# A change to a kernel

A Trainium2 kernel in Tile. Each change is traced through the code before it is run; then its result is given, and at the end why.

## The inputs

From the reference program:

~~~python
kernel_name = 'mk_perceiver_d2_seqx_r2_9d626f'
~~~

The reference program's inputs, by name, type and shape:

~~~text
x: float32 [8, 64, 512]
ctx_1024: float32 [8, 1601, 512]
mask_BxS2_bk0: bool [8, 1601]
L0_xattn_wq: float32 [512, 512]
L0_xattn_bq: float32 [512]
L0_xattn_wk: float32 [512, 512]
L0_xattn_bk: float32 [512]
L0_xattn_wv: float32 [512, 512]
L0_xattn_bv: float32 [512]
L0_xattn_wo: float32 [512, 512]
L0_xattn_bo: float32 [512]
L0_attn_Wq: float32 [16, 32, 32]
L0_attn_Wp: float32 [512, 512]
L0_attn_bp: float32 [512]
L0_ffn_gate_w: float32 [64, 512]
L0_ffn_gate_bias: float32 [64]
L0_ffn_Wg: float32 [64, 352, 512]
L0_ffn_Wu: float32 [64, 352, 512]
L0_ffn_Wd: float32 [64, 512, 352]
L0_ffn_Sg: float32 [704, 512]
L0_ffn_Su: float32 [704, 512]
L0_ffn_Sd: float32 [512, 704]
L1_xattn_Wq: float32 [512, 512]
L1_xattn_bq: float32 [512]
L1_xattn_Wkv: float32 [512, 1024]
L1_xattn_bkv: float32 [1024]
L1_xattn_Wo: float32 [512, 512]
L1_xattn_bo: float32 [512]
L1_attn_Wq: float32 [512, 512]
L1_attn_Wk: float32 [512, 512]
L1_attn_Wv: float32 [512, 512]
L1_attn_Wo: float32 [512, 512]
L1_attn_bo: float32 [512]
L1_ffn_rhs: float32 [512, 512]
~~~

## The kernel

This version passes the check below. Parts that the changes do not touch are left out, as marked.

~~~python
import math
from contextlib import ExitStack
import concourse.bass as bass
import concourse.tile as tile
from concourse import bass_isa, mybir
from concourse.masks import make_identity
from concourse._compat import with_exitstack
F32 = mybir.dt.float32
F32R = mybir.dt.float32r
BF16 = mybir.dt.bfloat16
F16 = mybir.dt.float16
I32 = mybir.dt.int32
U8 = mybir.dt.uint8
AF = mybir.ActivationFunctionType
ALU = mybir.AluOpType
AX = mybir.AxisListType
P = 128
B, S, D = 8, 64, 512
S2 = 1601
KEYS = 1608
H, HD = 16, 32
NT = B * S // P
NC = D // P
E, I = 64, 352
I_CHUNKS = ((0, 128), (128, 128), (256, 96))
NG, GS, TOPK_GROUP, TOPK = 8, 8, 4, 8
MAX_TILES = B * S * TOPK // P + E - 1
TILE_GROUPS = (56, 64, 80, MAX_TILES)
ROUTED_SCALE = 2.5
NEG = -1.0e30
MAGIC = 12582912.0
LN_EPS = 1e-5
INV_SQRT_HD = 1.0 / math.sqrt(HD)
KEY_CHUNKS = tuple((k, 256) for k in range(0, 1280, 256)) + ((1280, KEYS - 1280),)
KEY_TILES = tuple((k, min(P, KEYS - k)) for k in range(0, KEYS, P))
SCORE_CHUNK = KEYS // 4
NKT = len(KEY_TILES)
# ... lines 38 to 40 left out
def perceiver(
    ctx: ExitStack,
    tc: tile.TileContext,
    x,
# ... lines 45 to 67 left out
):
    nc = tc.nc
    const = ctx.enter_context(tc.tile_pool(name="const", bufs=1))
    brow = ctx.enter_context(tc.tile_pool(name="brow", bufs=2))
    small = ctx.enter_context(tc.tile_pool(name="small", bufs=4))
    dram = ctx.enter_context(tc.tile_pool(name="dram", bufs=1, space=bass.MemoryType.DRAM))
    ps = ctx.enter_context(tc.tile_pool(name="ps", bufs=4, space=bass.MemoryType.PSUM))
    ps2 = ctx.enter_context(tc.tile_pool(name="ps2", bufs=2, space=bass.MemoryType.PSUM))
    def bank(name, shape=(P, 512)):
        return ps.tile(list(shape), F32, tag="mm", name=name)
    def two_banks(name):
        return ps2.tile([P, 2, 512], F32, tag="half", name=name)
    turn = [0]
    def evacuate(dst, src):
        turn[0] ^= 1
        if turn[0]:
            nc.vector.tensor_copy(dst, src)
        else:
            nc.scalar.copy(dst, src)
    xs = []
    for t in range(NT):
        xt = const.tile([P, D], F32, tag=f"x{t}", name=f"x{t}")
        nc.sync.dma_start(out=xt, in_=x[t * P : (t + 1) * P, :])
        xs.append(xt)
    biasT = const.tile([P, 4, NC], F32, tag="biasT", name="biasT")
    nc.sync.dma_start(out=biasT, in_=bias_t)
    ident = const.tile([P, P], F32, tag="ident", name="ident")
    make_identity(nc, ident)
    eps = const.tile([P, 1], F32, tag="eps", name="eps")
    nc.gpsimd.memset(eps, LN_EPS)
    causal = const.tile([P, S], F32, tag="causal", name="causal")
    upper = const.tile([P, S], F32, tag="upper", name="upper")
# ... lines 100 to 111 left out
    before = const.tile([P, NG, NG], F32, tag="before", name="before")
# ... lines 113 to 118 left out
        fill=0.0,
# ... lines 120 to 122 left out
    yT = const.tile([P, NC, NT * P], F32, tag="yT", name="yT")
    def attention_pools(stack, layer):
        wp = stack.enter_context(tc.tile_pool(name=f"weights{layer}", bufs=4))
        qp = stack.enter_context(tc.tile_pool(name=f"q{layer}", bufs=1))
        q = qp.tile([P, NC, B, 2, S], F32, tag="qbd", name=f"qbd{layer}")
        nc.gpsimd.memset(q.rearrange("p c b h q -> p (c b h q)"), 0.0)
        return wp, q
    o_dram = dram.tile([MAX_TILES, P, D], F32, name="o_dram")
    n_sure = TILE_GROUPS[0]
    def clear_slots():
        with tc.tile_pool(name="zeros", bufs=1) as zp:
            z = zp.tile([P, D], F32, tag="z", name="z")
            nc.gpsimd.memset(z, 0.0)
            nc.sync.dma_start(
                out=o_dram[n_sure:].rearrange("j p d -> p j d"),
                in_=z.unsqueeze(1).to_broadcast([P, MAX_TILES - n_sure, D]),
            )
    def load_w(src, name):
        t = wpool.tile([P, NC, D], F32, tag="w", name=name)
        nc.sync.dma_start(out=t, in_=src.rearrange("(c p) n -> p c n", p=P))
        return t
    def load_row(i, name):
        t = brow.tile([P, D], F32, tag="brow", name=name)
        nc.sync.dma_start(out=t, in_=bias_r[i : i + 1, :].partition_broadcast(P))
        return t
    def layernorm(name, row_pool=None, both=False):
        mv = small.tile([P, NT, 2], F32, tag="mv", name=f"mv_{name}")
        for t in range(NT):
            st = small.tile([P, nc.vector.BN_STATS_DIM], F32, tag="bnst", name=f"st_{name}{t}")
            nc.vector.bn_stats(st, xs[t])
            nc.vector.bn_aggr(mv[:, t, :], st)
        rstd = small.tile([P, NT], F32, tag="rstd", name=f"rstd_{name}")
        nc.scalar.activation(rstd, mv[:, :, 1], AF.Sqrt, bias=eps, scale=1.0)
        nc.vector.reciprocal(rstd, rstd)
        rows = []
        stack = ExitStack()
        ypool = row_pool or stack.enter_context(tc.tile_pool(name=f"y_{name}", bufs=2))
        for t in range(NT):
            y = ypool.tile(
                [P, D], F32, tag="y", name=f"y_{name}{t}", bufs=NT if row_pool else 2
            )
            nc.vector.tensor_scalar(
                y, xs[t], mv[:, t, 0:1], rstd[:, t : t + 1], ALU.subtract, ALU.mult
            )
            rows.append(y)
            if row_pool is None or both:
                pt = bank(f"yTp_{name}{t}", (P, NC, P))
                for c in range(NC):
                    nc.tensor.transpose(pt[:, c, :], y[:, c * P : (c + 1) * P], ident)
                evacuate(yT[:, :, t * P : (t + 1) * P], pt)
        stack.close()
        return rows
    def put_q(psum, c, bias):
        for i in range(4):
            r = slice(32 * i, 32 * i + 32)
            dst = qbd[r, c, :, i % 2, :]
            src = psum[r, :].rearrange("p (b q) -> p b q", b=B)
            if bias is None:
                evacuate(dst, src)
            elif i % 2:
                nc.vector.tensor_scalar(dst, src, bias[r, c : c + 1], None, ALU.add)
            else:
                nc.scalar.activation(dst, src, AF.Identity, bias=bias[r, c : c + 1], scale=1.0)
    def project_T(w, srcT, c, name):
        p = bank(name)
        for k in range(NC):
            nc.tensor.matmul(
                p,
                lhsT=w[:, k, c * P : (c + 1) * P],
                rhs=srcT[:, k, :],
                start=(k == 0),
                stop=(k == NC - 1),
            )
        return p
    def project(w, srcT, t, name):
        p = bank(name)
        for k in range(NC):
            nc.tensor.matmul(
                p,
                lhsT=srcT[:, k, t * P : (t + 1) * P],
                rhs=w[:, k, :],
                start=(k == 0),
                stop=(k == NC - 1),
            )
        return p
    def add_bias_to_x(row):
        for t in range(NT):
            nc.gpsimd.tensor_tensor(xs[t], xs[t], row, ALU.add)
    def short_attention(pool, kT, vs, scale, masked, w_out, name):
        for t in range(NT):
# ... lines 213 to 227 left out
            pr = pool.tile([P, 16, S], F32, tag="pr", name=f"pr_{name}{t}", bufs=2)
# ... lines 229 to 233 left out
            mx = small.tile([P, 16], F32, tag="mx", name=f"mx_{name}{t}")
# ... lines 235 to 239 left out
            sm = small.tile([P, 16], F32, tag="sm", name=f"sm_{name}{t}")
# ... lines 241 to 243 left out
            prT = pool.tile([P, 2, NC, P], F32, tag="prT", name=f"prT_{name}{t}", bufs=2)
# ... lines 245 to 266 left out
            oT = pool.tile([P, NC, P], F32, tag="oT", name=f"oT_{name}{t}", bufs=2)
# ... lines 268 to 274 left out
    with ExitStack() as stack:
        wpool, qbd = attention_pools(stack, 0)
        pool = stack.enter_context(tc.tile_pool(name="att0", bufs=1))
        w_k = load_w(w0k, "w0k")
        cT = pool.tile([P, NC, B * S], F32, tag="cT", name="cT")
# ... lines 280 to 289 left out
        kT = pool.tile([P, NC, B * S], F32, tag="kT", name="kT0", bufs=2)
# ... lines 291 to 295 left out
        vs = []
        for t in range(NT):
            p = project(w_v, cT, t, f"v0p{t}")
            v = pool.tile([P, D], F32, tag="v", name=f"v0_{t}", bufs=2 * NT)
# ... lines 300 to 307 left out
        w_q = wpool.tile([P, NC, P], F32, tag="bd", name="a0q", bufs=1)
# ... lines 309 to 317 left out
        kT = pool.tile([P, NC, B * S], F32, tag="kT", name="kT1", bufs=2)
# ... lines 319 to 323 left out
        vs = []
        for t in range(NT):
# ... lines 326 to 334 left out
            v = pool.tile([P, D], F32, tag="v", name=f"v1_{t}", bufs=2 * NT)
# ... lines 336 to 339 left out
    with tc.tile_pool(name="moe", bufs=2) as pool, tc.tile_pool(name="route", bufs=2) as rt:
        gate = pool.tile([P, NC, E], F32, tag="gate", name="gate", bufs=1)
        nc.sync.dma_start(out=gate, in_=gate_wT.rearrange("(c p) e -> p c e", p=P))
        gbias = pool.tile([P, E], F32, tag="gbias", name="gbias", bufs=1)
        nc.sync.dma_start(out=gbias, in_=gate_bias.partition_broadcast(P))
        def load_expert(e, name):
            at = bass.ds(e, 1)
            w = pool.tile([P, 2 * NC * I + 2 * D], F32, tag="we", name=f"we{name}", bufs=3)
            nc.sync.dma_start(out=w, in_=we0[at].rearrange("o p n -> (o p) n"))
            w2 = pool.tile([96, D], F32, tag="we2", name=f"we2{name}", bufs=3)
            nc.sync.dma_start(out=w2, in_=we1[at].rearrange("o p n -> (o p) n"))
            g = w[:, 0 : NC * I].rearrange("p (c n) -> p c n", c=NC)
            u = w[:, NC * I : 2 * NC * I].rearrange("p (c n) -> p c n", c=NC)
            d = [w[:, 2 * NC * I : 2 * NC * I + D], w[:, 2 * NC * I + D :], w2]
            return g, u, d
        shared = [load_expert(E + i, f"s{i}") for i in range(2)]
        rows = layernorm("n2", pool, True)
        y_dram = dram.tile([NT * P, D], F32, name="y_dram")
        for t in range(NT):
            nc.sync.dma_start(out=y_dram[t * P : (t + 1) * P, :], in_=rows[t])
        iota_r = pool.tile([P, P], F32, tag="iota_r", name="iota_r", bufs=1)
# ... lines 361 to 363 left out
        token = pool.tile([P, NT], F32, tag="token", name="token", bufs=1)
# ... lines 365 to 367 left out
        ones = pool.tile([P, P], F32, tag="ones", name="ones", bufs=1)
        nc.gpsimd.memset(ones, 1.0)
        earlier = pool.tile([P, P], F32, tag="earlier", name="earlier", bufs=1)
# ... lines 371 to 381 left out
        for t in range(NT):
# ... lines 383 to 391 left out
            scores = rt.tile([P, E], F32, tag="scores", name=f"scores{t}")
            nc.scalar.activation(scores, pl[:, 0:E], AF.Sigmoid)
            choice = rt.tile([P, NG, GS], F32, tag="choice", name=f"choice{t}")
            choice_f = choice.rearrange("p g j -> p (g j)")
            nc.vector.tensor_tensor(choice_f, scores, gbias, ALU.add)
            top = rt.tile([P, NG, 8], F32, tag="top", name=f"top{t}")
            for g in range(NG):
                nc.vector.max(top[:, g, :], choice[:, g, :])
            gsum = rt.tile([P, NG], F32, tag="gsum", name=f"gsum{t}")
# ... lines 401 to 403 left out
            better = rt.tile([P, NG, NG], F32, tag="better", name=f"better{t}")
            equal = rt.tile([P, NG, NG], F32, tag="equal", name=f"equal{t}")
# ... lines 406 to 409 left out
            gmask = rt.tile([P, NG], F32, tag="gmask", name=f"gmask{t}")
# ... lines 411 to 416 left out
            best = rt.tile([P, 8], F32, tag="best", name=f"best{t}")
            nc.vector.max(best, choice_f)
            rest = rt.tile([P, E], F32, tag="rest", name=f"rest{t}")
# ... lines 420 to 422 left out
            sel = pool.tile([P, E], F32, tag="sel", name=f"sel{t}", bufs=NT)
            nc.vector.tensor_tensor(sel, rest, choice_f, ALU.not_equal)
            rw = pool.tile([P, E], F32, tag="rw", name=f"rw{t}", bufs=NT)
            nc.vector.tensor_tensor(rw, sel, scores, ALU.mult)
            den = rt.tile([P, 1], F32, tag="den", name=f"den{t}")
# ... lines 428 to 438 left out
        begun = rt.tile([E, NT], F32, tag="begun", name="begun")
# ... lines 440 to 443 left out
        n_tiles = rt.tile([E, 1], F32, tag="n_tiles", name="n_tiles")
# ... lines 445 to 450 left out
        upto = rt.tile([E, 1], F32, tag="upto", name="upto")
        nc.vector.tensor_copy(upto, pe[0:E, 0:1])
        passed = pool.tile([E, MAX_TILES + 1], F32, tag="passed", name="passed", bufs=1)
# ... lines 454 to 461 left out
        meta = pool.tile([1, MAX_TILES + 1], I32, tag="meta", name="meta", bufs=1)
# ... lines 463 to 468 left out
        lead = rt.tile([E, P], F32, tag="lead", name="lead")
# ... lines 470 to 474 left out
        base = pool.tile([P, E], F32, tag="base", name="base", bufs=1)
        nc.vector.tensor_scalar(base, pb[:, 0:E], float(P), 1.0, ALU.mult, ALU.add)
        slot = pool.tile([P, NT, TOPK], I32, tag="slot", name="slot", bufs=1)
        share = pool.tile([P, NT, TOPK], F32, tag="share", name="share", bufs=1)
        ptab = bank("ptab")
        for t in range(NT):
# ... lines 481 to 489 left out
            key = rt.tile([P, E], F32, tag="key", name=f"key{t}")
            nc.vector.tensor_tensor(key, pp[:, 0:E], base, ALU.add)
            nc.vector.tensor_tensor(key, key, chosen[t], ALU.mult)
            s8 = rt.tile([P, TOPK], F32, tag="s8", name=f"s8_{t}")
            nc.vector.max(s8, key)
            match = pool.tile([P, TOPK, E], F32, tag="match", name=f"match{t}")
# ... lines 496 to 506 left out
            jr = rt.tile([P, 2, TOPK], I32, tag="jr", name=f"jr{t}")
            nc.vector.tensor_scalar(jr[:, 0, :], slot[:, t, :], 7, None, ALU.logical_shift_right)
            nc.vector.tensor_scalar(jr[:, 1, :], slot[:, t, :], P - 1, None, ALU.bitwise_and)
            jrf = rt.tile([P, 2, TOPK], F32, tag="jrf", name=f"jrf{t}")
            nc.vector.tensor_copy(jrf, jr)
            in_row = pool.tile([P, TOPK, P], F16, tag="in_row", name=f"in_row{t}")
# ... lines 513 to 518 left out
            in_tile = pool.tile([P, TOPK, MAX_TILES], F16, tag="in_tile", name=f"in_tile{t}")
# ... lines 520 to 534 left out
        table = pool.tile([P, MAX_TILES], I32, tag="table", name="table", bufs=1)
        nc.vector.tensor_copy(table, ptab[:, 0:MAX_TILES])
        acc = [two_banks(f"acc{i}") for i in range(2)]
        def up_shared(i, hT):
            wg, wu, _ = shared[i]
            for ic, (i0, n) in enumerate(I_CHUNKS):
# ... lines 541 to 551 left out
                sg = pool.tile([P, NT * P], F32, tag="sgs", name=f"sgs{i}_{ic}")
                nc.scalar.activation(sg[0:n, :], pg[0:n, :], AF.Silu)
                nc.vector.tensor_tensor(hT[0:n, ic, :], pu[0:n, :], sg[0:n, :], ALU.mult)
        def down_shared(i, hT):
            for t in range(NT):
                for ic, (_, n) in enumerate(I_CHUNKS):
                    nc.tensor.matmul(
                        acc[t // 2][:, t % 2, :],
                        lhsT=hT[0:n, ic, t * P : (t + 1) * P],
                        rhs=shared[i][2][ic][0:n, :],
                        start=(i == 0 and ic == 0),
                        stop=(i == 1 and ic == 2),
                    )
        hTs = []
        for i in range(2):
            hTs.append(pool.tile([P, 3, NT * P], F32, tag="hTs", name=f"hTs{i}"))
# ... lines 568 to 575 left out
        def fetch(j):
            e = nc.sync.value_load(meta[0:1, j : j + 1], min_val=0, max_val=E - 1)
            loaded[j] = load_expert(e, f"_{j}")
            xg = pool.tile([P, D], F32, tag="xg", name=f"xg{j}", bufs=4)
            nc.gpsimd.indirect_dma_start(
                out=xg,
                out_offset=None,
                in_=y_dram,
                in_offset=bass.IndirectOffsetOnAxis(ap=table[:, j : j + 1], axis=0),
            )
            xgs[j] = xg
        xTs = {}
        hs = {}
        def turn_x(j):
            pt = bank(f"xTp{j}", (P, NC, P))
            for c in range(NC):
                nc.tensor.transpose(pt[:, c, :], xgs[j][:, c * P : (c + 1) * P], ident)
            xTs[j] = pool.tile([P, NC, P], F32, tag="xT", name=f"xT{j}")
            nc.vector.tensor_copy(xTs[j], pt)
            del xgs[j]
        def up(j):
# ... lines 597 to 607 left out
            sg = pool.tile([P, I], F32, tag="sg", name=f"sg{j}")
            nc.scalar.activation(sg, gu[:, 0, 0:I], AF.Silu)
            h = pool.tile([P, I], F32, tag="h", name=f"h{j}")
# ... lines 611 to 613 left out
        def turn_h(j):
            pt = bank(f"hTp{j}", (P, 3, P))
            for ic, (i0, n) in enumerate(I_CHUNKS):
                nc.tensor.transpose(pt[0:n, ic, :], hs[j][:, i0 : i0 + n], ident)
            hT = pool.tile([P, 3, P], F32, tag="hT", name=f"hT{j}")
            nc.scalar.copy(hT[:, 0:2, :], pt[:, 0:2, :])
            nc.scalar.copy(hT[0:96, 2, :], pt[0:96, 2, :])
            hs[j] = hT
        def down(j):
# ... lines 623 to 631 left out
            o = pool.tile([P, D], F32, tag="o", name=f"o{j}", bufs=3)
            evacuate(o, po)
            nc.sync.dma_start(out=o_dram[j], in_=o)
            del hs[j], loaded[j]
        def tiles(j0, j1, ready):
            n = ready
            turn_x(j0)
# ... lines 639 to 653 left out
        with tc.manual_schedule(engines=in_order):
            fetch(0)
            tiles(0, TILE_GROUPS[0], 1)
        for j0, j1 in zip(TILE_GROUPS, TILE_GROUPS[1:]):
            with tc.If(count > j0), tc.manual_schedule(engines=in_order):
                fetch(j0)
                tiles(j0, j1, 1)
        for t in range(NT):
            for k in range(TOPK):
                og = pool.tile([P, D], F32, tag="og", name=f"og{t}_{k}", bufs=4)
                nc.gpsimd.indirect_dma_start(
                    out=og,
                    out_offset=None,
                    in_=o_dram.rearrange("j p d -> (j p) d"),
                    in_offset=bass.IndirectOffsetOnAxis(ap=slot[:, t, k : k + 1], axis=0),
                )
                nc.vector.scalar_tensor_tensor(
                    xs[t], og, share[:, t, k : k + 1], xs[t], ALU.mult, ALU.add
                )
    k_dram = dram.tile([B, NC, P, KEYS], F32, name="k_dram")
    v_dram = dram.tile([B, KEYS, D], F32, name="v_dram")
    with ExitStack() as stack:
        kv = stack.enter_context(tc.tile_pool(name="kv", bufs=2))
        pool = stack.enter_context(tc.tile_pool(name="att1", bufs=2))
        def split(dst_hi, dst_lo, src, low_engine):
            nc.scalar.copy(dst_hi, src)
            low_engine.tensor_tensor(dst_lo, src, dst_hi, ALU.subtract)
        w_parts = []
        for i in range(2):
            parts = [kv.tile([P, NC, D], F32R, tag=f"w{i}{h}", name=f"w1kv{i}{h}", bufs=1) for h in "hl"]
            for k in range(NC):
                raw = kv.tile([P, NC, 256], F32, tag="ctx", name=f"w1kv{i}_{k}", bufs=1)
                raw = raw.rearrange("p c n -> p (c n)")[:, 0:D]
                nc.sync.dma_start(out=raw, in_=w1kv[k * P : (k + 1) * P, i * D : (i + 1) * D])
                split(parts[0][:, k, :], parts[1][:, k, :], raw, nc.vector)
            w_parts.append(parts)
        (wk_hi, wk_lo), (wv_hi, wv_lo) = w_parts
        def project_chunk(b, i):
            k0, n = KEY_CHUNKS[i]
            raw, hi, lo = (
                kv.tile([P, NC, n], t, tag=f"ctx{g}", name=f"ctx{g}{b}_{i}", bufs=1 if g == "" else 2)
                for g, t in (("", F32), ("h", F32R), ("l", F32R))
            )
            nc.sync.dma_start(
                out=raw, in_=ctxT[b, :, k0 : k0 + n].rearrange("(c p) k -> p c k", p=P)
            )
            split(hi, lo, raw, nc.gpsimd)
            kst = kv.tile([P, NC, n], F32, tag="kst", name=f"kst{b}_{i}", bufs=1)
            for c in range(NC):
                p = bank(f"k{b}_{i}_{c}")
                cs = slice(c * P, c * P + P)
                for k in range(NC):
                    for m, (w, x_) in enumerate(((wk_hi, hi), (wk_hi, lo), (wk_lo, hi))):
                        nc.tensor.matmul(
                            p[:, 0:n],
                            lhsT=w[:, k, cs],
                            rhs=x_[:, k, :],
                            start=(k == 0 and m == 0),
                            stop=(k == NC - 1 and m == 2),
                        )
                nc.scalar.activation(
                    kst[:, c, :], p[:, 0:n], AF.Identity, bias=biasT[:, BT_BK1, c : c + 1], scale=1.0
                )
            nc.sync.dma_start(
                out=k_dram[b, :, :, k0 : k0 + n].rearrange("c p k -> p c k"), in_=kst
            )
            nt = (n + P - 1) // P
            vst = kv.tile([P, nt, D], F32, tag="vst", name=f"vst{b}_{i}", bufs=1)
            for j in range(nt):
                o = j * P
                rows = min(P, n - o)
                p = bank(f"v{b}_{i}_{j}")
                for k in range(NC):
                    for m, (x_, w) in enumerate(((hi, wv_hi), (hi, wv_lo), (lo, wv_hi))):
                        nc.tensor.matmul(
                            p[0:rows, :],
                            lhsT=x_[:, k, o : o + rows],
                            rhs=w[:, k, :],
                            start=(k == 0 and m == 0),
                            stop=(k == NC - 1 and m == 2),
                        )
                evacuate(vst[0:rows, j, :], p[0:rows, :])
            full = n // P
            nc.sync.dma_start(
                out=v_dram[b, k0 : k0 + full * P, :].rearrange("(j p) n -> p j n", p=P),
                in_=vst[:, 0:full, :],
            )
            if full < nt:
                nc.sync.dma_start(
                    out=v_dram[b, k0 + full * P : k0 + n, :], in_=vst[0 : n - full * P, full, :]
                )
        fold = pool.tile([P, 64], F32, tag="fold", name="fold", bufs=1)
        nc.vector.tensor_tensor(fold, ident[:, 0:64], ident[:, 64:P], ALU.add)
        q_hi, q_lo = [], []
        for i in range(2):
            h = pool.tile([P, 8, 2, S], F32R, tag=f"q_hi{i}", name=f"q_hi{i}", bufs=1)
            nc.gpsimd.memset(h.rearrange("p a h q -> p (a h q)").bitcast(F32), 0.0)
            l = pool.tile([P, NC, 2, S], F32R, tag=f"q_lo{i}", name=f"q_lo{i}", bufs=1)
            nc.gpsimd.memset(l.rearrange("p a h q -> p (a h q)").bitcast(F32), 0.0)
            q_hi.append(h)
            q_lo.append(l)
        qT = pool.tile([P, NC, B, S], F32, tag="qT", name="qT", bufs=1)
        bv = load_row(BR_BV1, "bv1")
        masks = {}
        units = {}
        def split_queries(b):
            h, l = q_hi[b % 2], q_lo[b % 2]
            for i in range(4):
                par, hh = i // 2, i % 2
                r = slice(32 * i, 32 * i + 32)
                o = (32 * i + 64) % P
                by_pair = h.rearrange("p (c t) h q -> p c t h q", t=2)[:, :, par, hh, :]
                src = qT[r, :, b, :]
                nc.vector.tensor_copy(by_pair[r], src)
                nc.vector.tensor_copy(by_pair[o : o + 32], src)
                nc.vector.tensor_tensor(l[r, :, hh, :], src, by_pair[r], ALU.subtract)
            m8 = pool.tile([P, KEYS], U8, tag="m8", name=f"m8_{b}", bufs=1)
            nc.sync.dma_start(out=m8, in_=mask[b : b + 1, :].partition_broadcast(P))
            mb = pool.tile([P, KEYS], BF16, tag="mb", name=f"mb_{b}")
            nc.gpsimd.tensor_scalar(mb, m8, NEG, 0.0, ALU.mult, ALU.add)
            masks[b] = mb
        def load_unit(b, c):
            kr = pool.tile([P, KEYS], F32, tag="kr", name=f"kr{b}_{c}", bufs=1)
            nc.sync.dma_start(out=kr, in_=k_dram[b, c])
            ks = []
            for par in range(2):
                k = pool.tile([P, KEYS], F32R, tag="ks", name=f"ks{b}_{c}_{par}", bufs=3)
                own = slice(64 * par, 64 * par + 64)
                other = slice(64 - 64 * par, P - 64 * par)
                nc.scalar.copy(k[own], kr[own])
                nc.vector.tensor_tensor(k[other], kr[own], k[own], ALU.subtract)
                ks.append(k)
            vr = pool.tile([P, NKT, 2, 64], F32, tag="vr", name=f"vr{b}_{c}", bufs=1)
            last = KEYS - (NKT - 1) * P
            cs = slice(c * P, c * P + P)
            nc.sync.dma_start(
                out=vr[:, 0 : NKT - 1].rearrange("p j a d -> p j (a d)"),
                in_=v_dram[b, 0 : (NKT - 1) * P, cs].rearrange("(j p) d -> p j d", p=P),
            )
            nc.sync.dma_start(
                out=vr[0:last, NKT - 1].rearrange("p a d -> p (a d)"),
                in_=v_dram[b, (NKT - 1) * P :, cs],
            )
            vs = []
            for par in range(2):
                v = pool.tile([P, NKT, 2, 64], F32R, tag="vs", name=f"vs{b}_{c}_{par}", bufs=3)
                for r, j in (
                    (slice(0, P), slice(0, NKT - 1)),
                    (slice(0, last), slice(NKT - 1, NKT)),
                ):
                    split(v[r, j, 0, :], v[r, j, 1, :], vr[r, j, par], nc.vector)
                vs.append(v)
            units[b, c] = ks, vs
        def scores_of(b, pair):
            c, par = pair // 2, pair % 2
            own = slice(64 * par, 64 * par + 64)
            k = units[b, c][0][par]
            s = pool.tile([P, KEYS], F32, tag="s", name=f"s{b}_{pair}")
            mx = small.tile([P, 2], F32, tag="mx2", name=f"mx{b}_{pair}")
            for half in range(2):
                sc = two_banks(f"sc{b}_{pair}_{half}")
                h0 = 2 * half * SCORE_CHUNK
                for q in range(2):
                    at = slice(h0 + q * SCORE_CHUNK, h0 + (q + 1) * SCORE_CHUNK)
                    nc.tensor.matmul(
                        sc[:, q, 0:SCORE_CHUNK],
                        lhsT=q_hi[b % 2][:, pair].rearrange("p h q -> p (h q)"),
                        rhs=k[:, at],
                        start=True,
                        stop=False,
                    )
                    nc.tensor.matmul(
                        sc[:, q, 0:SCORE_CHUNK],
                        lhsT=q_lo[b % 2][own, c].rearrange("p h q -> p (h q)"),
                        rhs=k[own, at],
                        start=False,
                        stop=True,
                    )
                at = slice(h0, h0 + 2 * SCORE_CHUNK)
                nc.vector.tensor_tensor_reduce(
                    out=s[:, at].rearrange("p (a k) -> p a k", a=2),
                    in0=sc[:, :, 0:SCORE_CHUNK],
                    in1=masks[b][:, at].rearrange("p (a k) -> p a k", a=2),
                    scale=1.0,
                    scalar=-3.0e38,
                    op0=ALU.add,
                    op1=ALU.max,
                    accum_out=mx[:, half : half + 1],
                )
            nmx = small.tile([P, 1], F32, tag="nmx", name=f"nmx{b}_{pair}")
            nc.vector.tensor_scalar(nmx, mx[:, 0:1], mx[:, 1:2], -INV_SQRT_HD, ALU.max, ALU.mult)
            den = small.tile([P, 1], F32, tag="den2", name=f"den{b}_{pair}")
            nc.scalar.activation(s, s, AF.Exp, bias=nmx, scale=INV_SQRT_HD, accum_out=den)
            nc.vector.reciprocal(den, den)
            return b, pair, s, den
        def attend(b, pair, s, den):
            c, par = pair // 2, pair % 2
            vs = units[b, c][1][par]
            po = bank(f"po{b}_{pair}")
            for j0 in range(0, NKT, 4):
                group = list(enumerate(KEY_TILES))[j0 : j0 + 4]
                pt = bank(f"sTp{b}_{pair}_{j0}", (P, 4, P))
                for j, (k0, n) in group:
                    nc.tensor.transpose(pt[0:n, j - j0, :], s[:, k0 : k0 + n], ident)
                n, m = group[-1][1][1], len(group)
                sT = pool.tile([P, 4, 2, P], F32R, tag="sT", name=f"sT{b}_{pair}_{j0}", bufs=3)
                split(sT[0:n, 0:m, 0, :], sT[0:n, 0:m, 1, :], pt[0:n, 0:m, :], nc.vector)
                for j, (_, n) in group:
                    nc.tensor.matmul(
                        po[:, 0 : 2 * P],
                        lhsT=vs[0:n, j].rearrange("p a d -> p (a d)"),
                        rhs=sT[0:n, j - j0].rearrange("p a q -> p (a q)"),
                        start=(j == 0),
                        stop=(j == NKT - 1),
                    )
            lo = pool.tile([P, P], F32, tag="o_lo", name=f"o_lo{b}_{pair}")
            nc.scalar.copy(lo, po[:, P : 2 * P])
            ot = pool.tile([P, P], F32, tag="o", name=f"o{b}_{pair}")
            nc.vector.tensor_tensor(ot, po[:, 0:P], lo, ALU.add)
            pq = bank(f"pq{b}_{pair}")
            nc.tensor.matmul(pq[:, 0:64], lhsT=ot, rhs=fold, start=True, stop=True)
            for hh in range(2):
                r = slice(S * hh, S * hh + S)
                d0 = 64 * pair + HD * hh
                nc.vector.scalar_tensor_tensor(
                    heads[b][r, pair, :],
                    pq[r, HD * hh : HD * hh + HD],
                    den[r, :],
                    bv[r, d0 : d0 + HD],
                    ALU.mult,
                    ALU.add,
                )
        def merge_heads(b):
            if b % 2 == 0:
                oTs[b // 2] = pool.tile([P, 2, 2, P], F32, tag="oT1", name=f"oT1_{b}")
            oT = oTs[b // 2]
            pt = bank(f"oTp{b}", (P, 2, P))
            for g in range(2):
                nc.tensor.transpose(
                    pt[:, g, :],
                    heads[b][:, 4 * g : 4 * g + 4, :].rearrange("p a d -> p (a d)"),
                    ident,
                )
            q0 = (b % 2) * S
            for g in range(2):
                evacuate(
                    oT[:, g, :, q0 : q0 + S], pt[:, g, :].rearrange("p (h q) -> p h q", h=2)
                )
            if b % 2:
                t = b // 2
                pp = project(wo1, oT.rearrange("p g h q -> p (g h) q"), 0, f"pp1_{t}")
                nc.vector.tensor_tensor(xs[t], pp, xs[t], ALU.add)
        heads = {}
        oTs = {}
        chunks = [(b, i) for b in range(B) for i in range(len(KEY_CHUNKS))]
        n_chunks = len(KEY_CHUNKS)
        done = 0
        def project_to(n):
            nonlocal done
            while done < min(n, len(chunks)):
                project_chunk(*chunks[done])
                done += 1
        project_to(n_chunks)
        layernorm("n3")
        with tc.tile_pool(name="wq1", bufs=1) as qpool:
            for half in range(2):
                w_q = qpool.tile([P, NC, 2 * P], F32, tag="wq", name=f"w1q{half}")
                cs = slice(half * 2 * P, (half + 1) * 2 * P)
                nc.sync.dma_start(out=w_q, in_=w1q[:, cs].rearrange("(c p) n -> p c n", p=P))
                for c in range(2):
                    nc.scalar.activation(
                        qT[:, 2 * half + c].rearrange("p b q -> p (b q)"),
                        project_T(w_q, yT, c, f"q2p{half}{c}"),
                        AF.Identity,
                        bias=biasT[:, BT_BQ1, 2 * half + c : 2 * half + c + 1],
                        scale=1.0,
                    )
        bo = load_row(BR_BO1, "bo1")
# ... lines 932 to 934 left out
        pending = None
        for b in range(B):
            heads[b] = pool.tile([P, 8, HD], F32, tag="heads", name=f"heads{b}")
            split_queries(b)
            load_unit(b, 0)
            for pair in range(8):
                if pair % 2 == 1 and pair < 7:
                    load_unit(b, pair // 2 + 1)
                ready = scores_of(b, pair)
                if pending is not None:
                    attend(*pending)
                    if pair == 0:
                        merge_heads(b - 1)
                pending = ready
                project_to(n_chunks * (b + 1) + (pair + 1) * n_chunks // 8)
        attend(*pending)
        merge_heads(B - 1)
    wpool, qbd = attention_pools(ctx, 1)
    with tc.tile_pool(name="att2", bufs=1) as pool:
        w_q = load_w(a1q, "a1q")
# ... lines 955 to 960 left out
        kT = pool.tile([P, NC, B * S], F32, tag="kT", name="kT3")
        for c in range(NC):
            put_q(project_T(w_q, yT, c, f"q3p{c}"), c, None)
        for c in range(NC):
            evacuate(kT[:, c, :], project_T(w_k, yT, c, f"k3p{c}"))
        vs = []
        for t in range(NT):
            v = pool.tile([P, D], F32, tag="v", name=f"v3_{t}", bufs=NT)
            evacuate(v, project(w_v, yT, t, f"v3p{t}"))
            vs.append(v)
        add_bias_to_x(bo)
        amax = pool.tile([P, D], F32, tag="amax", name="amax")
        nc.vector.tensor_reduce(
            amax, w_f.rearrange("p c n -> p n c"), AX.X, ALU.max, apply_absolute_value=True
        )
        w_scale = pool.tile([P, D], F32, tag="w_scale", name="w_scale")
        nc.gpsimd.partition_all_reduce(w_scale, amax, P, bass_isa.ReduceOp.max)
        nc.vector.tensor_scalar(w_scale, w_scale, 1e-12, 1.0 / 127.0, ALU.max, ALU.mult)
        nc.vector.reciprocal(amax, w_scale)
        w_int = pool.tile([P, NC, D], BF16, tag="w_int", name="w_int")
        nc.vector.tensor_tensor(w_f, w_f, amax.unsqueeze(1).to_broadcast([P, NC, D]), ALU.mult)
        nc.vector.tensor_scalar(w_f, w_f, 127.0, -127.0, ALU.min, ALU.max)
        nc.vector.tensor_scalar(w_int, w_f, MAGIC, MAGIC, ALU.add, ALU.subtract)
        short_attention(pool, kT, vs, INV_SQRT_HD, True, w_o, "a1")
        rows = layernorm("n5", pool)
        for t, y in enumerate(rows):
            scale = small.tile([P, 1], F32, tag="yscale", name=f"yscale{t}")
            nc.vector.tensor_reduce(scale, y, AX.X, ALU.max, apply_absolute_value=True)
            nc.vector.tensor_scalar(scale, scale, 1e-12, 1.0 / 127.0, ALU.max, ALU.mult)
            inv = small.tile([P, 1], F32, tag="yinv", name=f"yinv{t}")
            nc.vector.reciprocal(inv, scale)
            nc.vector.tensor_scalar(y, y, inv, 127.0, ALU.mult, ALU.min)
            nc.vector.tensor_scalar(y, y, -127.0, MAGIC, ALU.max, ALU.add)
# ... lines 994 to 997 left out
            qT = pool.tile([P, NC, P], BF16, tag="qT", name=f"qT{t}", bufs=2)
# ... lines 999 to 1032 left out
    def up(w, shared):
        w = np.concatenate([w, shared.reshape(2, I, D)])
        return f(w.transpose(0, 2, 1).reshape(E + 2, NC, P, I).transpose(0, 2, 1, 3))
# ... lines 1036 to 1056 left out
def kernel(**inputs):
# ... lines 1058 to 1062 left out
    for name, a in _laid_out(inputs).items():
        arrays[f"in_{name}"] = a
        dt = mybir.dt.from_np(a.dtype)
        args.append(nc.dram_tensor(f"in_{name}", a.shape, dt, kind="ExternalInput").ap())
    out = nc.dram_tensor("out_0", (B * S, D), F32, kind="ExternalOutput").ap()
# ... lines 1068 to 1072 left out
~~~

## The check

Each version is built for the chip and then run in the instruction-level simulator with its race detector on. The run must end, and the outputs must be finite and agree with the reference within bounds. A version can fail by a data race, a semaphore race, a deadlock, NaN or inf, wrong values, a read of memory that it has not written, or a refusal by the build. The simulator fills memory that was never written with NaN and refuses most reads of bytes that still belong to an earlier tile. Tile gives a tile its slot at its first write; tiles of one tag take their slots in the order in which the code first writes them, while other ready work may be reordered; a deadlock over slots is found when the kernel is built.

## Change 1, to the kernel above

~~~diff
--- before.py
+++ after.py
@@ -34,6 +34,8 @@
 KEY_CHUNKS = tuple((k, 256) for k in range(0, 1280, 256)) + ((1280, KEYS - 1280),)
 KEY_TILES = tuple((k, min(P, KEYS - k)) for k in range(0, KEYS, P))
 SCORE_CHUNK = KEYS // 4
+EARLY = 1.5
+FILLED = 50
 NKT = len(KEY_TILES)
 BT_BQ0, BT_BK0, BT_BQ1, BT_BK1 = range(4)
 BR_BV0, BR_BO0, BR_BP0, BR_BV1, BR_BO1, BR_BO2 = range(6)
@@ -688,16 +690,20 @@
                 split(parts[0][:, k, :], parts[1][:, k, :], raw, nc.vector)
             w_parts.append(parts)
         (wk_hi, wk_lo), (wv_hi, wv_lo) = w_parts
+        staged = {}
+        def stage_chunk(b, i):
+            k0, n = KEY_CHUNKS[i]
+            raw = kv.tile([P, NC, n], F32, tag="ctx", name=f"ctx{b}_{i}", bufs=1)
+            nc.sync.dma_start(
+                out=raw, in_=ctxT[b, :, k0 : k0 + n].rearrange("(c p) k -> p c k", p=P)
+            )
+            hi = kv.tile([P, NC, n], F32R, tag="ctxh", name=f"ctxh{b}_{i}")
+            lo = kv.tile([P, NC, n], F32R, tag="ctxl", name=f"ctxl{b}_{i}")
+            split(hi, lo, raw, nc.gpsimd)
+            staged[b, i] = hi, lo
         def project_chunk(b, i):
             k0, n = KEY_CHUNKS[i]
-            raw, hi, lo = (
-                kv.tile([P, NC, n], t, tag=f"ctx{g}", name=f"ctx{g}{b}_{i}", bufs=1 if g == "" else 2)
-                for g, t in (("", F32), ("h", F32R), ("l", F32R))
-            )
-            nc.sync.dma_start(
-                out=raw, in_=ctxT[b, :, k0 : k0 + n].rearrange("(c p) k -> p c k", p=P)
-            )
-            split(hi, lo, raw, nc.gpsimd)
+            hi, lo = staged.pop((b, i))
             kst = kv.tile([P, NC, n], F32, tag="kst", name=f"kst{b}_{i}", bufs=1)
             for c in range(NC):
                 p = bank(f"k{b}_{i}_{c}")
@@ -714,6 +720,7 @@
                 nc.scalar.activation(
                     kst[:, c, :], p[:, 0:n], AF.Identity, bias=biasT[:, BT_BK1, c : c + 1], scale=1.0
                 )
+                yield
             nc.sync.dma_start(
                 out=k_dram[b, :, :, k0 : k0 + n].rearrange("c p k -> p c k"), in_=kst
             )
@@ -732,7 +739,11 @@
                             start=(k == 0 and m == 0),
                             stop=(k == NC - 1 and m == 2),
                         )
-                evacuate(vst[0:rows, j, :], p[0:rows, :])
+                    if k == 1:
+                        yield
+                nc.vector.tensor_copy(vst[0:rows, j, :], p[0:rows, :])
+                if j < nt - 1:
+                    yield
             full = n // P
             nc.sync.dma_start(
                 out=v_dram[b, k0 : k0 + full * P, :].rearrange("(j p) n -> p j n", p=P),
@@ -742,6 +753,15 @@
                 nc.sync.dma_start(
                     out=v_dram[b, k0 + full * P : k0 + n, :], in_=vst[0 : n - full * P, full, :]
                 )
+            yield
+        def project_all():
+            order = [(b, i) for b in range(B) for i in range(len(KEY_CHUNKS))]
+            stage_chunk(*order[0])
+            for n, at in enumerate(order):
+                for piece, _ in enumerate(project_chunk(*at)):
+                    if piece == 1 and n + 1 < len(order):
+                        stage_chunk(*order[n + 1])
+                    yield
         fold = pool.tile([P, 64], F32, tag="fold", name="fold", bufs=1)
         nc.vector.tensor_tensor(fold, ident[:, 0:64], ident[:, 64:P], ALU.add)
         q_hi, q_lo = [], []
@@ -772,17 +792,10 @@
             mb = pool.tile([P, KEYS], BF16, tag="mb", name=f"mb_{b}")
             nc.gpsimd.tensor_scalar(mb, m8, NEG, 0.0, ALU.mult, ALU.add)
             masks[b] = mb
+        raws = {}
         def load_unit(b, c):
             kr = pool.tile([P, KEYS], F32, tag="kr", name=f"kr{b}_{c}", bufs=1)
             nc.sync.dma_start(out=kr, in_=k_dram[b, c])
-            ks = []
-            for par in range(2):
-                k = pool.tile([P, KEYS], F32R, tag="ks", name=f"ks{b}_{c}_{par}", bufs=3)
-                own = slice(64 * par, 64 * par + 64)
-                other = slice(64 - 64 * par, P - 64 * par)
-                nc.scalar.copy(k[own], kr[own])
-                nc.vector.tensor_tensor(k[other], kr[own], k[own], ALU.subtract)
-                ks.append(k)
             vr = pool.tile([P, NKT, 2, 64], F32, tag="vr", name=f"vr{b}_{c}", bufs=1)
             last = KEYS - (NKT - 1) * P
             cs = slice(c * P, c * P + P)
@@ -794,84 +807,100 @@
                 out=vr[0:last, NKT - 1].rearrange("p a d -> p (a d)"),
                 in_=v_dram[b, (NKT - 1) * P :, cs],
             )
-            vs = []
-            for par in range(2):
-                v = pool.tile([P, NKT, 2, 64], F32R, tag="vs", name=f"vs{b}_{c}_{par}", bufs=3)
-                for r, j in (
-                    (slice(0, P), slice(0, NKT - 1)),
-                    (slice(0, last), slice(NKT - 1, NKT)),
-                ):
-                    split(v[r, j, 0, :], v[r, j, 1, :], vr[r, j, par], nc.vector)
-                vs.append(v)
-            units[b, c] = ks, vs
-        def scores_of(b, pair):
+            raws[b, c] = kr, vr
+        def split_pair(b, pair):
+            c, par = pair // 2, pair % 2
+            kr, vr = raws[b, c]
+            last = KEYS - (NKT - 1) * P
+            k = pool.tile([P, KEYS], F32R, tag="ks", name=f"ks{b}_{pair}", bufs=3)
+            own = slice(64 * par, 64 * par + 64)
+            other = slice(64 - 64 * par, P - 64 * par)
+            nc.scalar.copy(k[own], kr[own])
+            nc.vector.tensor_tensor(k[other], kr[own], k[own], ALU.subtract)
+            v = pool.tile([P, NKT, 2, 64], F32R, tag="vs", name=f"vs{b}_{pair}", bufs=3)
+            for r, j in ((slice(0, P), slice(0, NKT - 1)), (slice(0, last), slice(NKT - 1, NKT))):
+                split(v[r, j, 0, :], v[r, j, 1, :], vr[r, j, par], nc.gpsimd)
+            units[b, pair] = k, v
+        def score(b, pair, half):
             c, par = pair // 2, pair % 2
             own = slice(64 * par, 64 * par + 64)
-            k = units[b, c][0][par]
-            s = pool.tile([P, KEYS], F32, tag="s", name=f"s{b}_{pair}")
-            mx = small.tile([P, 2], F32, tag="mx2", name=f"mx{b}_{pair}")
-            for half in range(2):
-                sc = two_banks(f"sc{b}_{pair}_{half}")
-                h0 = 2 * half * SCORE_CHUNK
-                for q in range(2):
-                    at = slice(h0 + q * SCORE_CHUNK, h0 + (q + 1) * SCORE_CHUNK)
-                    nc.tensor.matmul(
-                        sc[:, q, 0:SCORE_CHUNK],
-                        lhsT=q_hi[b % 2][:, pair].rearrange("p h q -> p (h q)"),
-                        rhs=k[:, at],
-                        start=True,
-                        stop=False,
-                    )
-                    nc.tensor.matmul(
-                        sc[:, q, 0:SCORE_CHUNK],
-                        lhsT=q_lo[b % 2][own, c].rearrange("p h q -> p (h q)"),
-                        rhs=k[own, at],
-                        start=False,
-                        stop=True,
-                    )
-                at = slice(h0, h0 + 2 * SCORE_CHUNK)
-                nc.vector.tensor_tensor_reduce(
-                    out=s[:, at].rearrange("p (a k) -> p a k", a=2),
-                    in0=sc[:, :, 0:SCORE_CHUNK],
-                    in1=masks[b][:, at].rearrange("p (a k) -> p a k", a=2),
-                    scale=1.0,
-                    scalar=-3.0e38,
-                    op0=ALU.add,
-                    op1=ALU.max,
-                    accum_out=mx[:, half : half + 1],
-                )
+            k = units[b, pair][0]
+            if half == 0:
+                probs[b, pair] = (
+                    pool.tile([P, KEYS], F32, tag="s", name=f"s{b}_{pair}"),
+                    small.tile([P, 2], F32, tag="mx2", name=f"mx{b}_{pair}"),
+                )
+            s, mx = probs[b, pair]
+            sc = two_banks(f"sc{b}_{pair}_{half}")
+            h0 = 2 * half * SCORE_CHUNK
+            for q in range(2):
+                at = slice(h0 + q * SCORE_CHUNK, h0 + (q + 1) * SCORE_CHUNK)
+                nc.tensor.matmul(
+                    sc[:, q, 0:SCORE_CHUNK],
+                    lhsT=q_hi[b % 2][:, pair].rearrange("p h q -> p (h q)"),
+                    rhs=k[:, at],
+                    start=True,
+                    stop=False,
+                )
+                nc.tensor.matmul(
+                    sc[:, q, 0:SCORE_CHUNK],
+                    lhsT=q_lo[b % 2][own, c].rearrange("p h q -> p (h q)"),
+                    rhs=k[own, at],
+                    start=False,
+                    stop=True,
+                )
+            at = slice(h0, h0 + 2 * SCORE_CHUNK)
+            nc.vector.tensor_tensor_reduce(
+                out=s[:, at].rearrange("p (a k) -> p a k", a=2),
+                in0=sc[:, :, 0:SCORE_CHUNK],
+                in1=masks[b][:, at].rearrange("p (a k) -> p a k", a=2),
+                scale=1.0,
+                scalar=-3.0e38,
+                op0=ALU.add,
+                op1=ALU.max,
+                accum_out=mx[:, half : half + 1],
+            )
+        def exponentiate(b, pair):
+            s, mx = probs[b, pair]
             nmx = small.tile([P, 1], F32, tag="nmx", name=f"nmx{b}_{pair}")
             nc.vector.tensor_scalar(nmx, mx[:, 0:1], mx[:, 1:2], -INV_SQRT_HD, ALU.max, ALU.mult)
             den = small.tile([P, 1], F32, tag="den2", name=f"den{b}_{pair}")
             nc.scalar.activation(s, s, AF.Exp, bias=nmx, scale=INV_SQRT_HD, accum_out=den)
+            probs[b, pair] = s, den
+        groups = [list(enumerate(KEY_TILES))[j0 : j0 + 4] for j0 in range(0, NKT, 4)]
+        def turn_s(b, pair, g):
+            group = groups[g]
+            s = probs[b, pair][0]
+            pt = bank(f"sTp{b}_{pair}_{g}", (P, 4, P))
+            for j, (k0, n) in group:
+                nc.tensor.transpose(pt[0:n, j % 4, :], s[:, k0 : k0 + n], ident)
+            n, m = group[-1][1][1], len(group)
+            sT = pool.tile([P, 4, 2, P], F32R, tag="sT", name=f"sT{b}_{pair}_{g}", bufs=3)
+            split(sT[0:n, 0:m, 0, :], sT[0:n, 0:m, 1, :], pt[0:n, 0:m, :], nc.vector)
+            turned[b, pair, g] = sT
+        def weigh(b, pair, g):
+            sT = turned.pop((b, pair, g))
+            if g == 0:
+                sums[b, pair] = bank(f"po{b}_{pair}")
+            for j, (_, n) in groups[g]:
+                nc.tensor.matmul(
+                    sums[b, pair][:, 0 : 2 * P],
+                    lhsT=units[b, pair][1][0:n, j].rearrange("p a d -> p (a d)"),
+                    rhs=sT[0:n, j % 4].rearrange("p a q -> p (a q)"),
+                    start=(j == 0),
+                    stop=(j == NKT - 1),
+                )
+        def add_parts(b, pair):
+            ot = pool.tile([P, 2, P], F32, tag="o", name=f"o{b}_{pair}")
+            nc.scalar.copy(ot.rearrange("p a q -> p (a q)"), sums[b, pair][:, 0 : 2 * P])
+            sums[b, pair] = sums[b, pair], ot
+        def put_heads(b, pair):
+            po, ot = sums.pop((b, pair))
+            den = probs.pop((b, pair))[1]
+            pq = po[:, 2 * P : 2 * P + 64]
+            for i in range(2):
+                nc.tensor.matmul(pq, lhsT=ot[:, i], rhs=fold, start=(i == 0), stop=(i == 1))
             nc.vector.reciprocal(den, den)
-            return b, pair, s, den
-        def attend(b, pair, s, den):
-            c, par = pair // 2, pair % 2
-            vs = units[b, c][1][par]
-            po = bank(f"po{b}_{pair}")
-            for j0 in range(0, NKT, 4):
-                group = list(enumerate(KEY_TILES))[j0 : j0 + 4]
-                pt = bank(f"sTp{b}_{pair}_{j0}", (P, 4, P))
-                for j, (k0, n) in group:
-                    nc.tensor.transpose(pt[0:n, j - j0, :], s[:, k0 : k0 + n], ident)
-                n, m = group[-1][1][1], len(group)
-                sT = pool.tile([P, 4, 2, P], F32R, tag="sT", name=f"sT{b}_{pair}_{j0}", bufs=3)
-                split(sT[0:n, 0:m, 0, :], sT[0:n, 0:m, 1, :], pt[0:n, 0:m, :], nc.vector)
-                for j, (_, n) in group:
-                    nc.tensor.matmul(
-                        po[:, 0 : 2 * P],
-                        lhsT=vs[0:n, j].rearrange("p a d -> p (a d)"),
-                        rhs=sT[0:n, j - j0].rearrange("p a q -> p (a q)"),
-                        start=(j == 0),
-                        stop=(j == NKT - 1),
-                    )
-            lo = pool.tile([P, P], F32, tag="o_lo", name=f"o_lo{b}_{pair}")
-            nc.scalar.copy(lo, po[:, P : 2 * P])
-            ot = pool.tile([P, P], F32, tag="o", name=f"o{b}_{pair}")
-            nc.vector.tensor_tensor(ot, po[:, 0:P], lo, ALU.add)
-            pq = bank(f"pq{b}_{pair}")
-            nc.tensor.matmul(pq[:, 0:64], lhsT=ot, rhs=fold, start=True, stop=True)
             for hh in range(2):
                 r = slice(S * hh, S * hh + S)
                 d0 = 64 * pair + HD * hh
@@ -883,6 +912,7 @@
                     ALU.mult,
                     ALU.add,
                 )
+            del units[b, pair]
         def merge_heads(b):
             if b % 2 == 0:
                 oTs[b // 2] = pool.tile([P, 2, 2, P], F32, tag="oT1", name=f"oT1_{b}")
@@ -905,15 +935,17 @@
                 nc.vector.tensor_tensor(xs[t], pp, xs[t], ALU.add)
         heads = {}
         oTs = {}
-        chunks = [(b, i) for b in range(B) for i in range(len(KEY_CHUNKS))]
-        n_chunks = len(KEY_CHUNKS)
+        pieces = project_all()
+        per_batch = sum(NC + 2 * ((n + P - 1) // P) for _, n in KEY_CHUNKS)
         done = 0
-        def project_to(n):
+        def fill(n):
             nonlocal done
-            while done < min(n, len(chunks)):
-                project_chunk(*chunks[done])
+            for _ in range(n):
+                if next(pieces, pieces) is pieces:
+                    return
                 done += 1
-        project_to(n_chunks)
+        n_early = int(EARLY * per_batch)
+        fill(n_early)
         layernorm("n3")
         with tc.tile_pool(name="wq1", bufs=1) as qpool:
             for half in range(2):
@@ -932,23 +964,59 @@
         add_bias_to_x(bo)
         wo1 = yT
         nc.sync.dma_start(out=wo1, in_=w1o.rearrange("(c p) n -> p c n", p=P))
-        pending = None
-        for b in range(B):
-            heads[b] = pool.tile([P, 8, HD], F32, tag="heads", name=f"heads{b}")
-            split_queries(b)
-            load_unit(b, 0)
-            for pair in range(8):
-                if pair % 2 == 1 and pair < 7:
-                    load_unit(b, pair // 2 + 1)
-                ready = scores_of(b, pair)
-                if pending is not None:
-                    attend(*pending)
-                    if pair == 0:
-                        merge_heads(b - 1)
-                pending = ready
-                project_to(n_chunks * (b + 1) + (pair + 1) * n_chunks // 8)
-        attend(*pending)
-        merge_heads(B - 1)
+        probs, turned, sums = {}, {}, {}
+        slots = [(b, pair) for b in range(B) for pair in range(8)]
+        total = B * per_batch
+        def ahead(n):
+            if n < len(slots):
+                b, pair = slots[n]
+                if pair == 0:
+                    split_queries(b)
+                if pair % 2 == 0:
+                    load_unit(b, pair // 2)
+        ahead(0)
+        split_pair(*slots[0])
+        ahead(1)
+        split_pair(*slots[1])
+        ahead(2)
+        for half in range(2):
+            score(*slots[0], half)
+        exponentiate(*slots[0])
+        for n, now in enumerate(slots):
+            b, pair = now
+            if pair == 0:
+                heads[b] = pool.tile([P, 8, HD], F32, tag="heads", name=f"heads{b}")
+            goal = min(total, n_early + (n + 1) * (total - n_early) // FILLED)
+            n_fill = goal - done
+            def part(i):
+                fill(n_fill * (i + 1) // 6 - n_fill * i // 6)
+            after = slots[n + 1] if n + 1 < len(slots) else None
+            if after:
+                score(*after, 0)
+            part(0)
+            if after:
+                score(*after, 1)
+                exponentiate(*after)
+            turn_s(*now, 0)
+            part(1)
+            turn_s(*now, 1)
+            weigh(*now, 0)
+            if n + 2 < len(slots):
+                split_pair(*slots[n + 2])
+            ahead(n + 3)
+            part(2)
+            turn_s(*now, 2)
+            turn_s(*now, 3)
+            weigh(*now, 1)
+            part(3)
+            weigh(*now, 2)
+            weigh(*now, 3)
+            add_parts(*now)
+            part(4)
+            put_heads(*now)
+            if pair == 7:
+                merge_heads(b)
+            part(5)
     wpool, qbd = attention_pools(ctx, 1)
     with tc.tile_pool(name="att2", bufs=1) as pool:
         w_q = load_w(a1q, "a1q")
~~~

### Trace

1. The diff, in order.
 - Constants `EARLY = 1.5` and `FILLED = 50` are added.
 - `project_chunk` becomes a generator. The load and split of a context chunk move to `stage_chunk` (tags `ctx` bufs 1, `ctxh` and `ctxl` at the pool's default of 2), handed over through `staged`.
 - Yields are placed after each K column block, in the middle of each V accumulation, and after V copies. The V copy moves to `nc.vector.tensor_copy`.
 - `project_all` walks all 48 chunks and stages one ahead.
 - `load_unit` only loads `kr` and `vr`. `split_pair` makes `ks` and `vs` per pair, with V's low part on `nc.gpsimd`.
 - `scores_of` becomes `score` and `exponentiate`. `attend` becomes `turn_s`, `weigh`, `add_parts` and `put_heads`. Tag `o_lo` goes, `o` doubles, and `pq` moves into columns 256 to 319 of the `po` bank.
 - `project_to` becomes `fill`, and the main loop is software-pipelined over 64 slots.

2. Piece count. The formula is `NC + 2 * ((n + P - 1) // P)`. A 256-key chunk gives 4 + 4 = 8, and the 328-key chunk gives 4 + 6 = 10, so `per_batch` = 5·8 + 10 = 50. The real yields for nt = 2 are four in K, then j=0 yields at k==1 and after the copy, j=1 yields at k==1, and one more follows the DMAs: 8. For nt = 3 the count is 4 + 5 + 1 = 10. They agree, and a batch's fiftieth yield stands after its last `v_dram` write, so done ≥ 50(b+1) means batch b is wholly issued.

3. Is a batch read from DRAM before its writes are issued? `load_unit(b, 0)` runs in `ahead(n + 3)` at n = 8b − 3. Finished by the previous trip is `75 + n*325//50`, capped at 400.
 - b=0: 75 against 50.
 - b=1, n=5: 75 + 32 = 107 against 100.
 - b=2, n=13: 159 against 150.
 - b=3, n=21: 211 against 200.
 - b=4, n=29: 263 against 250.
 - b=5, n=37: 315 against 300.
 - b=6, n=45: 367 against 350.
 - b=7, n=53: 75 + 344 = 419, capped to 400, against 400.
 Every read follows its writes in the code, and `k_dram` and `v_dram` are pool tiles, so the read-after-write edge is drawn. The tightest margin is zero, at b=7, where the goal is already the total.

4. Staging. `stage_chunk(*order[0])` precedes the loop. At `piece == 1` of chunk n, chunk n+1 is staged, and every chunk has at least 8 pieces, so `staged.pop` always finds its key. Raw `ctx` (1 slot) is free once the previous split has read it. `ctxh` for n+1 takes the slot of n−1, whose last matmul was issued before chunk n began. The 75 early pieces end after piece 0 of chunk 3 of batch 1. Chunk 3's tiles stay live across `layernorm("n3")` in the outer `kv` pool, and no PSUM group is open there.

5. `kst` and `vst` have one slot each. Does an interrupted chunk overwrite them? The next chunk's first `kst` write comes after the earlier chunk's DMA from `kst` in code order. The same holds for `vst`, so the release exists before the wait.

6. PSUM `mm`, four banks. Which tiles can be live together? A V bank may stay open across `if k == 1: yield`. `po` lives from `weigh(*now, 0)` to `put_heads`. `turn_s` 2 and 3 add two more: v, po, pt2, pt3 make 4. pt2 is freed by a split that waits only for an `sT` slot. No release of pt2 depends on a later `mm` tile.
 A strict rotation would matter here, since `po` outlives more than four successors, but slots come from a free pool, so only the live count decides.
 At `merge_heads`, `po` has been read for the last time. The open V bank, `oTp` and `pp1` make three.

7. Interleaving inside an open V accumulation. Its k=0,1 matmuls sit in their own bank, and other groups start in other banks. The Trainium skill's PSUM page says a start clears written bits only over the bank it writes, so the half sum survives to k=2,3.

8. `pq` inside the `po` bank. `nc.tensor.matmul(pq, ... start=(i == 0))` clears the bits of the whole bank. Is `po` still needed? `stop=(j == NKT - 1)` ended its group, and `add_parts` copied columns 0 to 255 before. The pq matmul reads `ot`, so it waits for the ScalarE copy that reads the bank, and TensorE cannot meet that read. VectorE's reads of `pq` follow both matmuls. Columns 256 to 319 fit in 512, and the second matmul adds to bits the first has set.
 Arithmetic: (hi + lo)ᵀ·fold, now as two products in fp32 instead of a sum first. The value is the same up to rounding.

9. `sT` with three slots. `turn_s` 0 and 1 take two, and `weigh` 0 frees the first. `turn_s` 2 takes the third, and `turn_s` 3 takes the one freed. `weigh` 1 to 3 then free the rest. The next trip's `turn_s` 0 needs only slots whose reader is already issued. Four live ones never occur.

10. `ks` and `vs`, three slots each. Before the loop pairs 0 and 1 are split. Trip 0 splits pair 2 with `ks`0 already scored. On trip n, `split_pair` of n+2 takes the slot of n−1, last read by `score` on trip n−2 (or by the preamble) and by `weigh` on trip n−1. Last split is pair 63 on trip 61. `units[b, pair]` is deleted only in `put_heads`.

11. `kr` and `vr`, one slot each. Trip 1 splits pair 3 (unit 1), then `ahead(4)` loads unit 2. Both pairs of a unit are always split before the next load. Trip 0: `split_pair` of pair 2 uses unit 1, loaded by `ahead(2)`. On trip 5, pair 7 is split before `ahead(8)` loads `(1, 0)`. Rows 72 to 127 of `vr`'s last tile are never written, and the split reads `slice(0, last)` there.

12. `split_queries(b)` comes earlier, on trip 8b − 3, while batch b−1 is scored. It writes `q_hi[b % 2]`, whose last reader was batch b−2. `mb` has two slots and only batch b−1's is live. `m8` was read by the earlier conversion. `qT` is complete before `ahead(0)`.

13. `s` has two slots. `score(*after, 0)` for n+1 takes that of n−1, whose `turn_s` 3 was issued on trip n−1. `probs` holds (s, mx) until `exponentiate` replaces it by (s, den), and both halves have run by then. `den2` has four slots for two live values. The reciprocal in `put_heads` is after Exp and before its use. `heads[b]` is created at pair 0, before the first `put_heads`, and merged at pair 7.

14. Legality. The V low part on GpSimd has `v` and `vr`, both SBUF, and fp32 to F32R output as in the staged split. No PSUM operand reaches GpSimd: the `sT` split keeps `nc.vector`. The new V copy is a VectorE read of PSUM in fp32. GpSimd waits for ScalarE's high part through `v` itself.

15. Index check of `turn_s`. `j % 4` equals the old `j - j0`, since groups start at multiples of four. The last group is j=12, n=72, m=1, writes `pt[0:72, 0]` and is read in the same rows.

16. Space. `o_lo` was 2·512 bytes and is removed, `o` grows from 2·512 to 2·1024. The net is 0 bytes, and the other tags keep size and count.

17. Python state. `fill` stops after the 400th yield at most, since `goal` is capped. The six `part` counts telescope to `n_fill`, so `done` equals `goal` after each trip.

18. Weighing. No fault was met. The riskiest new accesses are the batch-ahead reads of `k_dram` and `v_dram`, closed by the `goal = min(total, ...)` line with 400 of 400 at b=7. Next are the long-lived `po` and V banks, closed by the live count of four. The forecast is a pass, with some doubt left for how slots are granted to banks held open that long.

Verdict before the run: it passes the check (chance of passing: 86 in 100).

### Result

The version passed the check.

## Why change 1 passed

A near version produced NaN or inf:

~~~text
NonfiniteError: v_dram_6631 has 9216 nan elements, 100%
~~~

From that version to this one:

~~~diff
--- before.py
+++ after.py
@@ -35,5 +35,5 @@
 KEY_TILES = tuple((k, min(P, KEYS - k)) for k in range(0, KEYS, P))
 SCORE_CHUNK = KEYS // 4
-EARLY = 1
+EARLY = 1.5
 FILLED = 50
 NKT = len(KEY_TILES)
@@ -945,5 +945,6 @@
                     return
                 done += 1
-        fill(EARLY * per_batch)
+        n_early = int(EARLY * per_batch)
+        fill(n_early)
         layernorm("n3")
         with tc.tile_pool(name="wq1", bufs=1) as qpool:
@@ -986,5 +987,5 @@
             if pair == 0:
                 heads[b] = pool.tile([P, 8, HD], F32, tag="heads", name=f"heads{b}")
-            goal = min(total, EARLY * per_batch + (n + 1) * (total - EARLY * per_batch) // FILLED)
+            goal = min(total, n_early + (n + 1) * (total - n_early) // FILLED)
             n_fill = goal - done
             def part(i):
~~~

The place most easily broken is a new batch's read of `k_dram` and `v_dram`. `ahead(n + 3)` calls `load_unit(b, 0)` on trip n = 8b − 3, after `part(0)` and `part(1)`. Batch b's last `v_dram` write precedes yield 50(b+1).

With `n_early = int(EARLY * per_batch)` = 75, the load for b=1 on trip 5 comes after 75 + 5·325//50 = 107 pieces plus 2 of that trip's 7. That is 109, against 100 needed. Later batches have more slack until the cap of 400.

With `EARLY = 1` the pace is 7 per trip, so the counts are 50 + 7n + 2:
- b=1: 87 against 100.
- b=2: 143 against 150.
- b=3: 199 against 200.
- b=4: 255 against 250.

At 87, batch 1 lacks its last two chunks of V. The message's 9216 elements are 72·128, the size of the load `v_dram[b, (NKT - 1) * P :, cs]`, and they are all NaN. The message does not name the batch; b=1 is likely.

The deciding rule comes from the code and the message: Tile can order a read after writes issued earlier in the code, but cannot make it wait for writes issued later. The simulator then finds the unwritten bytes as NaN.

On a chip. No chip run of this version is shown, and a pass in the simulator leaves that open.

The trace in hindsight. Steps 2 and 3 decided it: the yield count of 50 per batch, with the last V write before the fiftieth, and the batch-by-batch comparison. Recounted, all eight rows hold. Step 3 leaves out the two parts already filled on the loading trip, which only adds slack. The pass settles the doubt in step 18, at least for the build and simulator: the banks held open across yields obtained slots without deadlock. No step rested on left-out lines.

To carry over. When producer work is spread over a consumer loop by a quota, count for each batch the pieces issued before its first prefetch, at the prefetch's own trip and place in the trip, and compare with the piece that issues its last write.
